# A change to a kernel

A Trainium2 kernel in raw Bass. Each change is traced through the code before it is run; then its result is given, and at the end why.

## The inputs

From the reference program:

~~~python
kernel_name = 'mk_gnn_preln_d2_gnn_r8_8da96c'
~~~

The reference program's inputs, by name, type and shape:

~~~text
x: float32 [1250, 512]
src: int32 [21250]
dst: int32 [21250]
edge_attr_20: float32 [21250, 20]
edge_attr_3: float32 [21250, 3]
edge_weight: float32 [21250]
L0_gnn_W_in2f_s: float32 [128, 128]
L0_gnn_W_in2f_v: float32 [128, 128]
L0_gnn_Wf1: float32 [20, 128]
L0_gnn_bf1: float32 [128]
L0_gnn_Wf2: float32 [128, 768]
L0_gnn_bf2: float32 [768]
L0_gnn_W1_s: float32 [256, 128]
L0_gnn_W1_v: float32 [256, 128]
L0_gnn_W2_s: float32 [128, 128]
L0_gnn_W2_v: float32 [128, 128]
L1_gnn_W1: float32 [128, 512]
L1_gnn_b1: float32 [128]
L1_gnn_W2: float32 [64, 128]
L1_gnn_b2: float32 [64]
L1_gnn_Wd1: float32 [128, 64]
L1_gnn_bd1: float32 [128]
L1_gnn_Wd2: float32 [256, 128]
L1_gnn_bd2: float32 [256]
L1_gnn_Wd3: float32 [512, 256]
L1_gnn_bd3: float32 [512]
~~~

## The kernel

This version passes the check below. Parts that the changes do not touch are left out, as marked.

~~~python
from contextlib import ExitStack
import numpy as np
import concourse.bass as bass
import concourse.mybir as mybir
F32 = mybir.dt.float32
BF16 = mybir.dt.bfloat16
F16 = mybir.dt.float16
I32 = mybir.dt.int32
U32 = mybir.dt.uint32
ALU = mybir.AluOpType
ACT = mybir.ActivationFunctionType
AX_X = mybir.AxisListType.X
P = 128
N = 1250
NB = (N + P - 1) // P
NPAD = NB * P
LAST = N - (NB - 1) * P
E = 21250
EP, EC = 125, 170
SW = 64
SB = NPAD // SW
HALF = NPAD // 2
GT = 3
GROUPS = 62
NT = GROUPS * GT
assert NT >= (E + SB * (P - 1)) // P and GROUPS % 2 == 0
NTX = NT + 2 * GT
D = 512
C = 128
RBF = 20
RW = 32
CO, SRCL, KEYS, KEYD, DST = 20, 24, 25, 26, 27
NOBODY = 2000.0
Y0 = float(1.0 / np.sqrt(4.0 * np.pi))
Y1 = float(np.sqrt(3.0 / (4.0 * np.pi)))
EPS = 1e-5
SORT_UNROLL = 10
def gnn_kernel(nc, a, out):
    ctx = ExitStack()
    with ctx:
        def sem(name):
            return ctx.enter_context(nc.semaphore(name))
        def keep(name, shape, dt):
            return ctx.enter_context(nc.sbuf_tensor(name, shape, dt))
        rec_dram = nc.dram_tensor("rec_dram", [E + 1, RW], F32).ap()
        node_dram = nc.dram_tensor("node_dram", [NPAD, D], F32).ap()
        AGG = keep("AGG", [P, SB, D], F32)
        AT = keep("AT", [P, SB, HALF], F32)
        X = keep("X", [P, NB, D], F32)
        EIDX = keep("EIDX", [P, NTX], U32)
        FLUSH = keep("FLUSH", [1, NT + 1], I32)
        BLOCK = keep("BLOCK", [1, NT + 1], I32)
        ident = keep("ident", [P, P], F32)
        onesf = keep("onesf", [P, P], F32)
        w2p = keep("w2p", [P, 4, C], F32)
        bias3 = keep("bias3", [3, D], BF16)
        ones3 = keep("ones3", [3, P], BF16)
        wf1 = keep("wf1", [GT * RW, GT, C], F32)
        bf1c = keep("bf1c", [P, 1], F32)
        w1s = keep("w1s", [P, 2, C], F32)
        w1v = keep("w1v", [P, 2, C], F32)
        w2s = keep("w2s", [P, C], F32)
        w2v = keep("w2v", [P, C], F32)
        w1T = keep("w1T", [P, 4, P], F32)
        w2T = keep("w2T", [P, SW], F32)
        wd1T = keep("wd1T", [P, P], F32)
        wd2T = keep("wd2T", [P, 2 * P], F32)
        wd3T = keep("wd3T", [P, 2, D], F32)
        b1c = keep("b1c", [P, 1], F32)
        b2c = keep("b2c", [P, 1], F32)
        bd1c = keep("bd1c", [P, 1], F32)
        bd2c = keep("bd2c", [P, 2], F32)
        bd3r = keep("bd3r", [P, D], F32)
        epsc = keep("epsc", [P, 1], F32)
        halfc = keep("halfc", [P, 1], F32)
        iota64 = keep("iota64", [P, SW], F32)
        iotah = keep("iotah", [P, HALF], F16)
        prologue(nc, a, locals())
        edge_loop(nc, locals())
        epilogue(nc, out, locals())
def spread(ap, axis, n):
    shape = list(ap.shape)
    shape[axis] = n
    return ap.broadcast_to(shape)
class Chain:
    def __init__(self, engine, semaphore):
        self.engine, self.semaphore, self.count = engine, semaphore, 0
    def link(self, instruction):
        self.count += 1
        instruction.then_inc(self.semaphore, 1)
        self.engine.wait_ge(self.semaphore, self.count)
def prologue(nc, a, k):
    AGG, AT, X, EIDX, FLUSH = k["AGG"], k["AT"], k["X"], k["EIDX"], k["FLUSH"]
# ... lines 94 to 96 left out
    with ExitStack() as ctx:
        def sb(name, shape, dt):
            return ctx.enter_context(nc.sbuf_tensor("sort_" + name, shape, dt))
        def ps(name, shape, dt=F32):
            return ctx.enter_context(nc.psum_tensor("sort_" + name, shape, dt))
        def sem(name):
            return ctx.enter_context(nc.semaphore("sort_" + name))
        REC = sb("REC", [EP, EC, RW], F32)
        rec0 = sb("rec0", [1, RW], F32)
        srci = sb("srci", [EP, EC], I32)
        dsti = sb("dsti", [EP, EC], I32)
        tmpi = sb("tmpi", [EP, EC], I32)
        dirs = sb("dirs", [EP, EC, 3], F32)
        rcut = sb("rcut", [EP, EC], F32)
# ... lines 111 to 114 left out
        lane = sb("lane", [EP, EC], F32)
        tile = sb("tile", [EP, EC], F32)
        MASK = AT[0:EP, :, 0:EC]
        scanflat = AGG[:, :, :].rearrange("p b d -> p (b d)")[0:EP, 0:SB * EC]
        SCAN = scanflat.rearrange("p (b c) -> p b c", b=SB)
        zeros = sb("zeros", [EP, 2 * NTX], BF16)
        le = AGG[0:1, :, :].rearrange("p b d -> p (b d)")[:, 0:(NT + 1) * (SB - 1)].rearrange("p (t b) -> p t b", b=SB - 1)
        cum = sb("cum", [EP, SB], F32)
        cumx = sb("cumx", [EP, SB], F32)
        cnt = sb("cnt", [EP, SB], F32)
        adj = sb("adj", [EP, SB], F32)
        nti = sb("nti", [P, SB], I32)
        ntf = sb("ntf", [P, SB], F32)
        incl = sb("incl", [P, SB], F32)
        excl = sb("excl", [P, SB], F32)
        tcol = sb("tcol", [1, NT + 1], F32)
        blkt = sb("blkt", [1, NT + 2], F32)
        neq = sb("neq", [1, NT + 1], F32)
        upper = sb("upper", [P, P], F32)
        iotab = sb("iotab", [P, SB], F32)
        iotal = sb("iotal", [P, P], BF16)
        iotat = sb("iotat", [P, NTX], BF16)
        colno = sb("colno", [P, EC], F32)
        partno = sb("partno", [P, 1], F32)
        RING = SORT_UNROLL
        lhot = sb("lhot", [EP, RING, P], BF16)
        thot = sb("thot", [EP, RING, 2, NTX], BF16)
        eidf = sb("eidf", [P, NTX], F32)
        win = sb("win", [P, 2, C], F32)
        w1raw = sb("w1raw", [P, D], F32)
        w2raw = sb("w2raw", [SW, P], F32)
        wd1raw = sb("wd1raw", [P, 2, SW], F32)
        wd2raw = sb("wd2raw", [P, 2, P], F32)
        wd3raw = sb("wd3raw", [P, 4, 2 * P], F32)
        wf2raw = sb("wf2raw", [P, D], F32)
        bf2r = sb("bf2r", [3, D], F32)
        bhi = sb("bhi", [3, D], BF16)
# ... lines 152 to 158 left out
        shift = sb("shift", [P, NB], F32)
        spare = AGG[:, :, :].rearrange("p b d -> p (b d)")[:, SB * EC + EC:]
        H = spare[:, 0:2 * D].rearrange("p (i d) -> p i d", i=2)
        sq = spare[0:EP, 2 * D:2 * D + 3 * EC].rearrange("p (c i) -> p c i", i=3)
        HT = sb("HT", [P, 2, 4, P], F32)
        GS = sb("GS", [P, 2, D], F32)
# ... lines 165 to 207 left out
        def _(sp):
            sp.dma_start(srci[:, :], a["src"].rearrange("(p c) -> p c", p=EP)).then_inc(s_edges, 16)
            sp.dma_start(dsti[:, :], a["dst"].rearrange("(p c) -> p c", p=EP)).then_inc(s_edges, 16)
            sp.dma_start(dirs[:, :, :], a["edge_attr_3"].rearrange("(p c) i -> p c i", p=EP)).then_inc(s_dirs, 16)
            sp.dma_start(rcut[:, :], a["edge_weight"].rearrange("(p c) -> p c", p=EP)).then_inc(s_dirs, 16)
            sp.wait_ge(s_xzero, 1)
            sp.dma_start(X[:, 0:NB - 1, :],
                         a["x"][0:(NB - 1) * P, :].rearrange("(b p) d -> p b d", p=P)).then_inc(s_x, 16)
            sp.dma_start(X[0:LAST, NB - 1, :], a["x"][(NB - 1) * P:N, :]).then_inc(s_x, 16)
            for i, name in enumerate(("W_in2f_s", "W_in2f_v")):
                sp.dma_start(win[:, i, :], a["L0_gnn_" + name]).then_inc(s_raw, 16)
            sp.dma_start(w1raw[:, :], a["L1_gnn_W1"]).then_inc(s_raw, 16)
            sp.dma_start(w2raw[:, :], a["L1_gnn_W2"]).then_inc(s_raw, 16)
            for i in range(2):
                sp.dma_start(wd1raw[:, i, :], a["L1_gnn_Wd1"]).then_inc(s_raw, 16)
            sp.dma_start(wd2raw[:, :, :], a["L1_gnn_Wd2"].rearrange("(j p) n -> p j n", p=P)).then_inc(s_raw, 16)
            sp.dma_start(wd3raw[:, :, :], a["L1_gnn_Wd3"].rearrange("(j p) n -> p j n", p=P)).then_inc(s_raw, 16)
            sp.dma_start(wf2raw[:, :], a["L0_gnn_Wf2"][:, 0:D]).then_inc(s_raw, 16)
            for i in range(3):
                sp.dma_start(bf2r[i:i + 1, :], a["L0_gnn_bf2"][0:D].rearrange("(o n) -> o n", o=1)).then_inc(s_raw, 16)
            sp.wait_ge(s_rec, 1)
            sp.dma_start(rec_dram[1:E + 1, :].rearrange("(p c) w -> p c w", p=EP), REC[:, :, :]).then_inc(s_recs, 16)
            sp.dma_start(rec_dram[0:1, :], rec0[:, :]).then_inc(s_recs, 16)
            for b in range(NB):
                sp.wait_ge(s_gc, b + 1)
                sp.dma_start(node_dram[b * P:(b + 1) * P, :], GS[:, b % 2, :]).then_inc(s_gout[b % 2], 16)
            for i in range(2):
                sp.wait_ge(s_gout[i], 16 * (NB // 2))
            sp.wait_ge(s_recs, 32)
        @block.scalar
        def _(act):
            act.dma_start(REC[:, :, 0:RBF], a["edge_attr_20"].rearrange("(p c) w -> p c w", p=EP)).then_inc(s_attr, 16)
            n = 0
            act.wait_ge(s_xzero, 2)
            for i in range(GT):
                act.dma_start(wf1[RW * i:RW * i + RBF, i, :], a["L0_gnn_Wf1"]).then_inc(s_weights, 16)
            act.dma_start(k["bf1c"][:, :], a["L0_gnn_bf1"].rearrange("(p o) -> p o", o=1)).then_inc(s_weights, 16)
            for w, name in ((k["w1s"], "W1_s"), (k["w1v"], "W1_v")):
                act.dma_start(w[:, :, :], a["L0_gnn_" + name].rearrange("(f k) c -> f k c", k=2)).then_inc(s_weights, 16)
            for w, name in ((k["w2s"], "W2_s"), (k["w2v"], "W2_v")):
                act.dma_start(w[:, :], a["L0_gnn_" + name]).then_inc(s_weights, 16)
            act.dma_start(k["b1c"][:, :], a["L1_gnn_b1"].rearrange("(p o) -> p o", o=1)).then_inc(s_weights, 16)
            for i in range(2):
                act.dma_start(k["b2c"][SW * i:SW * i + SW, :],
                              a["L1_gnn_b2"].rearrange("(p o) -> p o", o=1)).then_inc(s_weights, 16)
            act.dma_start(k["bd1c"][:, :], a["L1_gnn_bd1"].rearrange("(p o) -> p o", o=1)).then_inc(s_weights, 16)
            for i in range(2):
                act.dma_start(k["bd2c"][:, i:i + 1],
                              a["L1_gnn_bd2"][P * i:P * i + P].rearrange("(p o) -> p o", o=1)).then_inc(s_weights, 16)
            act.dma_start(k["bd3r"][:, :], spread(a["L1_gnn_bd3"].rearrange("(o n) -> o n", o=1), 0, P)).then_inc(s_weights, 16)
            act.wait_ge(s_norm2, 1)
            act.activation(norm[:, :], gain[:, :], ACT.Sqrt).then_inc(s_norm, 1)
            act.wait_ge(s_var, 1)
            act.wait_ge(s_const, 1)
            act.activation(std[:, :], mv[:, :, 1], ACT.Sqrt, bias=k["epsc"][:, 0:1]).then_inc(s_std, 1)
            act.wait_ge(s_ln, 1)
            def normalise(b):
                if b >= 2:
                    act.wait_ge(s_ht, b - 1)
                act.activation(H[:, b % 2, :], X[:, b, :], ACT.Relu, bias=shift[:, b:b + 1],
                               scale=rstd[:, b:b + 1]).then_inc(s_h, 1)
            normalise(0)
            for b in range(NB):
                if b + 1 < NB:
                    normalise(b + 1)
                act.wait_ge(s_ht, b + 1)
                act.copy(HT[:, b % 2, :, :].rearrange("p c n -> p (c n)"), psT[:, b % 2, :]).then_inc(s_htc, 1)
                act.wait_ge(s_g, b + 1)
                if b >= 2:
                    act.wait_ge(s_gout[b % 2], 16 * (b // 2))
                act.mul(GS[:, b % 2, :], psG[:, b % 2, :], float(C) ** -0.5).then_inc(s_gc, 1)
            for n, dst in enumerate((k["w1T"][:, :, :].rearrange("p c n -> p (c n)"), None,
                                     k["wd3T"][:, 0, :], k["wd3T"][:, 1, :])):
                act.wait_ge(s_wt, n + 1)
                if dst is not None:
                    act.copy(dst, psW[:, :]).then_inc(s_wtc, 1)
                else:
                    act.copy(k["w2T"][:, :], psW[:, 0:SW])
                    act.copy(k["wd1T"][:, :], psW[:, P:2 * P])
                    act.copy(k["wd2T"][:, :], psW[:, 2 * P:4 * P]).then_inc(s_wtc, 1)
            act.wait_ge(s_weights, 16 * 15)
        @block.gpsimd
        def _(pool):
            chain = Chain(pool, p_chain)
            pool.memset(X[:, NB - 1, :], 0.0).then_inc(s_xzero, 1)
            pool.memset(wf1[:, :, :], 0.0).then_inc(s_xzero, 1)
            pool.memset(k["epsc"][:, :], EPS)
            pool.memset(k["halfc"][:, :], 0.5)
            pool.memset(zeros[:, :], 0.0)
            pool.memset(ones3[:, :], 1.0)
            pool.memset(REC[:, :, DST + 1:RW], 0.0)
            chain.link(pool.memset(rec0[:, :], 0.0))
            chain.link(pool.memset(rec0[:, SRCL:KEYD + 1], NOBODY))
            pool.iota(iotab[:, :], [[1, SB]], base=0, channel_multiplier=0, allow_small_or_imprecise_dtypes=True)
            pool.iota(iotal[:, :], [[1, P]], base=0, channel_multiplier=0, allow_small_or_imprecise_dtypes=True)
            pool.iota(iotat[:, :], [[1, NTX]], base=0, channel_multiplier=0, allow_small_or_imprecise_dtypes=True)
            pool.iota(colno[:, :], [[1, EC]], base=1, channel_multiplier=0, allow_small_or_imprecise_dtypes=True)
            pool.iota(partno[:, :], [[0, 1]], base=0, channel_multiplier=1, allow_small_or_imprecise_dtypes=True)
            pool.iota(tcol[:, :], [[1, NT + 1]], base=0, channel_multiplier=0, allow_small_or_imprecise_dtypes=True)
            pool.iota(k["iota64"][:, :], [[1, SW]], base=0, channel_multiplier=0, allow_small_or_imprecise_dtypes=True)
            pool.iota(k["iotah"][:, :], [[1, HALF]], base=0, channel_multiplier=0, allow_small_or_imprecise_dtypes=True)
            chain.link(pool.memset(onesf[:, :], 1.0))
            chain.link(pool.affine_select(out=ident[:, :], in_=onesf[:, :], compare_op=ALU.is_equal, fill=0.0, base=0,
                                          pattern=[[-1, P]], channel_multiplier=1))
            pool.affine_select(out=upper[:, :], in_=onesf[:, :], compare_op=ALU.is_ge, fill=0.0, base=-1,
                               pattern=[[1, P]], channel_multiplier=-1).then_inc(s_const, 1)
            pool.wait_ge(s_const, 1)
            pool.sem_inc(s_iden, 1)
            pool.wait_ge(s_pos, 1)
            pool.memset(AT[:, :, :], 0.0).then_inc(p_zero, 1)
            pool.wait_ge(s_le, 1)
            pool.wait_ge(s_ht, NB)
            pool.memset(AGG[:, :, :], 0.0).then_inc(p_zero, 1)
            pool.wait_ge(p_zero, 2)
        @block.vector
        def _(dve):
# ... lines 324 to 328 left out
            link(dve.tensor_scalar(tmpi[:, :], srci[:, :], SW - 1, None, ALU.bitwise_and))
            dve.tensor_scalar(hi[:, :], dsti[:, :], float(HALF), None, ALU.is_ge).then_inc(v_chain, 1)
            chain.count += 1
            dve.tensor_copy(REC[:, :, SRCL], tmpi[:, :]).then_inc(v_chain, 1)
# ... lines 333 to 354 left out
            dve.wait_ge(s_dirs, 32)
            link(dve.tensor_tensor(sq, dirs[:, :, :], dirs[:, :, :], ALU.mult))
            dve.tensor_reduce(gain[:, :], sq, AX_X, ALU.add).then_inc(s_norm2, 1)
            dve.wait_ge(s_tot, 1)
            link(dve.tensor_scalar(nti[:, :], psC[:, SB:2 * SB], float(P - 1), None, ALU.add))
            link(dve.tensor_scalar(nti[:, :], nti[:, :], 7, None, ALU.logical_shift_right))
            link(dve.tensor_copy(ntf[:, :], nti[:, :]))
            link(dve.tensor_tensor_scan(incl[:, :], ntf[:, :], onesf[:, 0:SB], 0.0, ALU.add, ALU.mult))
            link(dve.tensor_tensor(excl[:, :], incl[:, :], ntf[:, :], ALU.subtract))
            link(dve.tensor_tensor(adj[:, :], psC[0:EP, 0:SB], cumx[:, :], ALU.subtract))
            link(dve.scalar_tensor_tensor(out=adj[:, :], in0=excl[0:EP, :], scalar=float(P), in1=adj[:, :],
                                          op0=ALU.mult, op1=ALU.add))
            link(dve.tensor_tensor(SCAN, SCAN,
                                   spread(adj[:, :].rearrange("p (b o) -> p b o", o=1), 2, EC), ALU.add))
            link(dve.tensor_tensor(SCAN, SCAN, MASK, ALU.mult))
            link(dve.tensor_reduce(lane[:, :], SCAN.rearrange("p b c -> p c b"), AX_X, ALU.add))
            link(dve.tensor_scalar(tmpi[:, :], lane[:, :], -1.0, None, ALU.add))
            link(dve.tensor_scalar(dsti[:, :], tmpi[:, :], 7, None, ALU.logical_shift_right))
            link(dve.tensor_copy(tile[:, :], dsti[:, :]))
            link(dve.tensor_scalar(tmpi[:, :], tmpi[:, :], P - 1, None, ALU.bitwise_and))
            dve.tensor_copy(lane[:, :], tmpi[:, :]).then_inc(s_pos, 1)
            dve.wait_ge(s_pos, 1)
            dve.wait_ge(s_norm, 1)
            link(dve.reciprocal(norm[:, :], norm[:, :]))
            link(dve.scalar_tensor_tensor(out=gain[:, :], in0=norm[:, :], scalar=Y1, in1=rcut[:, :],
                                          op0=ALU.mult, op1=ALU.mult))
            dve.wait_ge(s_attr, 16)
            for i in range(3):
                link(dve.tensor_tensor(REC[:, :, CO + 1 + i], dirs[:, :, i], gain[:, :], ALU.mult))
            dve.tensor_scalar(REC[:, :, CO], rcut[:, :], Y0, None, ALU.mult).then_inc(s_rec, 1)
            dve.wait_ge(s_std, 1)
            link(dve.reciprocal(rstd[:, :], std[:, :]))
            dve.scalar_tensor_tensor(out=shift[:, :], in0=mv[:, :, 0], scalar=-1.0, in1=rstd[:, :],
                                     op0=ALU.mult, op1=ALU.mult).then_inc(s_ln, 1)
            link(dve.tensor_tensor(le, spread(tcol[:, :].rearrange("p (t o) -> p t o", o=1), 2, SB - 1),
                                   spread(incl[0:1, 0:SB - 1].rearrange("p (o b) -> p o b", o=1), 1, NT + 1), ALU.is_ge))
            link(dve.tensor_reduce(blkt[:, 1:NT + 2], le, AX_X, ALU.add))
            dve.sem_inc(s_le, 1)
            link(dve.tensor_scalar(blkt[:, 0:1], blkt[:, 1:2], 0.0, None, ALU.add))
            link(dve.memset(blkt[:, NT + 1:NT + 2], float(SB)))
            link(dve.tensor_tensor(neq[:, :], blkt[:, 0:NT + 1], blkt[:, 1:NT + 2], ALU.not_equal))
            dve.tensor_copy(FLUSH[:, :], neq[:, :])
            dve.tensor_copy(k["BLOCK"][:, :], blkt[:, 0:NT + 1])
            dve.wait_ge(s_raw, 16 * 12)
            dve.tensor_copy(w2p[:, :, :].rearrange("p (k h) f -> p h f k", k=2),
                            wf2raw[:, :].rearrange("p (h f k) -> p h f k", h=2, k=2))
            link(dve.tensor_copy(bsum[:, :].rearrange("p (k h f) -> p h f k", k=2, h=2),
                                 bf2r[:, :].rearrange("p (h f k) -> p h f k", h=2, k=2)))
            link(dve.tensor_copy(bhi[:, :], bsum[:, :]))
            link(dve.tensor_tensor(bres[:, :], bsum[:, :], bhi[:, :], ALU.subtract))
            link(dve.tensor_copy(bmid[:, :], bres[:, :]))
            link(dve.tensor_tensor(bres[:, :], bres[:, :], bmid[:, :], ALU.subtract))
            link(dve.tensor_scalar(bsum[:, :], bhi[:, :], ident[0:3, 0:1], None, ALU.mult))
            link(dve.scalar_tensor_tensor(out=bsum[:, :], in0=bmid[:, :], scalar=ident[0:3, 1:2], in1=bsum[:, :],
                                          op0=ALU.mult, op1=ALU.add))
            link(dve.scalar_tensor_tensor(out=bias3[:, :], in0=bres[:, :], scalar=ident[0:3, 2:3], in1=bsum[:, :],
                                          op0=ALU.mult, op1=ALU.add))
            dve.wait_ge(s_weights, 16 * 15)
            dve.tensor_scalar(k["w1s"][:, 0, :], k["w1s"][:, 0, :], float(2 * C) ** -0.5, None, ALU.mult)
            dve.tensor_scalar(k["w1s"][:, 1, :], k["w1s"][:, 1, :], float(6 * C) ** -0.5, None, ALU.mult)
            dve.tensor_scalar(k["w1v"][:, :, :], k["w1v"][:, :, :], float(2 * C) ** -0.5, None, ALU.mult)
            dve.tensor_scalar(k["w2s"][:, :], k["w2s"][:, :], float(C) ** -0.5, None, ALU.mult)
            link(dve.tensor_scalar(k["w2v"][:, :], k["w2v"][:, :], float(C) ** -0.5, None, ALU.mult))
            with dve.Fori(0, EC // SORT_UNROLL) as i:
                for u in range(SORT_UNROLL):
                    c = SORT_UNROLL * i + u
                    r = u
                    if u % (RING // 2) == 0:
                        dve.wait_ge(s_hotfree, 2 * i + u // (RING // 2) + 1)
                    dve.tensor_scalar(lhot[:, r, :], iotal[0:EP, :], lane[:, bass.ds(c, 1)], None, ALU.is_equal)
                    dve.tensor_scalar(thot[:, r, 0, :], iotat[0:EP, :], tile[:, bass.ds(c, 1)], partno[0:EP, :],
                                      ALU.is_equal, ALU.mult)
                    dve.tensor_scalar(thot[:, r, 1, :], iotat[0:EP, :], tile[:, bass.ds(c, 1)],
                                      colno[0:EP, bass.ds(c, 1)], ALU.is_equal, ALU.mult).then_inc(s_hot, 1)
            dve.wait_ge(s_perm, 1)
            link(dve.tensor_scalar(eidf[:, :], psE[:, 0:NTX], float(EC), None, ALU.mult))
            link(dve.tensor_tensor(EIDX[:, :], psE[:, NTX:2 * NTX], eidf[:, :], ALU.add))
        @block.tensor
        def _(pe):
# ... lines 434 to 466 left out
            for n, job in enumerate(jobs):
# ... lines 468 to 471 left out
                last.then_inc(s_wt, 1)
            pe.matmul(psE[:, 0:2 * NTX], zeros[0:1, 0:P], zeros[0:1, 0:2 * NTX], start=True, stop=False,
                      skip_group_check=True).then_inc(s_hotfree, 2)
            with pe.Fori(0, EC // SORT_UNROLL) as i:
                for u in range(SORT_UNROLL):
                    r = u
                    pe.wait_ge(s_hot, SORT_UNROLL * i + u + 1)
                    mm = pe.matmul(psE[:, 0:2 * NTX], lhot[:, r, :], thot[:, r, :, :].rearrange("p k t -> p (k t)"),
                                   start=False, stop=False, skip_group_check=True)
                    if (r + 1) % (RING // 2) == 0:
                        mm.then_inc(s_hotfree, 1)
            pe.matmul(psE[:, 0:2 * NTX], zeros[0:1, 0:P], zeros[0:1, 0:2 * NTX], start=False, stop=True,
                      skip_group_check=True).then_inc(s_perm, 1)
def edge_loop(nc, k):
    AGG, AT, EIDX, FLUSH, BLOCK = k["AGG"], k["AT"], k["EIDX"], k["FLUSH"], k["BLOCK"]
    ident, w2p, bias3, ones3, wf1, bf1c = k["ident"], k["w2p"], k["bias3"], k["ones3"], k["wf1"], k["bf1c"]
    halfc, iota64, iotah = k["halfc"], k["iota64"], k["iotah"]
    rec_dram, node_dram = k["rec_dram"], k["node_dram"]
    UN = 2 * GT
    with ExitStack() as ctx:
        def sb(name, shape, dt):
            return ctx.enter_context(nc.sbuf_tensor("loop_" + name, shape, dt))
        def ps(name, shape, dt=F32):
            return ctx.enter_context(nc.psum_tensor("loop_" + name, shape, dt))
        def sem(name):
            return ctx.enter_context(nc.semaphore("loop_" + name))
        stage = sb("stage", [P, 2, GT], U32)
        rec = sb("rec", [P, 2, GT, RW], F32)
        node = sb("node", [P, 2, GT, D], F32)
        fT = sb("fT", [GT * RW, P], F32)
        absz = sb("absz", [P, GT * P], F32)
        expz = sb("expz", [P, GT * P], F32)
        logz = sb("logz", [P, GT * P], F32)
        relz = sb("relz", [P, GT * P], F32)
        h = sb("h", [P, 2, GT * P], F32)
        hot = sb("hot", [P, 2, GT, SW], F32)
        shot = sb("shot", [P, 2, GT, 4, SW], F32)
        khot = sb("khot", [P, 2, GT, P], BF16)
        dhot = sb("dhot", [P, 2, GT, HALF], BF16)
        prod = sb("prod", [P, 2, 8, C], F32)
        zrow = sb("zrow", [1, D], BF16)
        psW = ps("psW", [P, 2, D])
        psZ = ps("psZ", [P, D])
        psF = ps("psF", [P, D])
        psA = ps("psA", [P, D])
        psN = ps("psN", [P, 2, D])
        staged = sem("staged")
        rec_in = [sem(f"rec_in{q}") for q in range(2)]
        node_in = [sem(f"node_in{q}") for q in range(2)]
        rec_turned = sem("rec_turned")
# ... lines 522 to 532 left out
        prod_done = sem("prod_done")
        summed = sem("summed")
        copied = sem("copied")
        flushed = sem("flushed")
        zeroed = sem("zeroed")
        pool_turn = sem("pool_turn")
        block = ctx.enter_context(nc.Block())
        @block.gpsimd
        def _(pool):
            def gather_rec(q):
                for j in range(GT):
                    pool.indirect_dma_start(out=rec[:, q, j, :], out_offset=None, in_=rec_dram,
                                            in_offset=bass.IndirectOffsetOnAxis(ap=stage[:, q, j:j + 1], axis=0)
                                            ).then_inc(rec_in[q], 16)
            def gather_node(q):
                for j in range(GT):
                    pool.indirect_dma_start(out=node[:, q, j, :], out_offset=None, in_=node_dram,
                                            in_offset=bass.IndirectOffsetOnAxis(
                                                ap=rec[:, q, j, DST:DST + 1].bitcast(U32), axis=0)
                                            ).then_inc(node_in[q], 16)
            pool.wait_ge(staged, 1)
            gather_rec(0)
            pool.wait_ge(staged, 2)
            gather_rec(1)
            pool.wait_ge(rec_in[0], 16 * GT)
            gather_node(0)
            with pool.Fori(0, GROUPS // 2) as i:
                for q in range(2):
                    s = 2 * i + q
                    pool.wait_ge(staged, s + 3)
                    pool.wait_ge(keys_ready, s + 1)
                    pool.wait_ge(shot_ready, s + 1)
                    pool.wait_ge(rec_turned, s + 1)
                    pool.wait_ge(node_in[q], 16 * GT * (i + 1))
                    pool.sem_inc(pool_turn, 1)
                    gather_rec(q)
                    pool.wait_ge(rec_in[1 - q], 16 * GT * (i + 1 + q))
                    pool.wait_ge(prod_done, GT * s + 1)
                    pool.sem_inc(pool_turn, 1)
                    gather_node(1 - q)
            for q in range(2):
                pool.wait_ge(rec_in[q], 16 * GT * (GROUPS // 2 + 1))
            pool.wait_ge(node_in[0], 16 * GT * (GROUPS // 2 + 1))
        @block.scalar
        def _(act):
            def attributes():
                for j in range(GT):
                    rows = slice(RW * j, RW * j + RBF)
                    last = act.copy(fT[rows, :], psF[rows, 0:P])
                last.then_inc(fT_ready, 1)
            def soften(n):
                act.wait_ge(z_ready, n + 1)
                act.wait_ge(h_ready, n + 1)
                act.activation(absz[:, :], psZ[:, 0:GT * P], ACT.Abs, bias=bf1c[:, 0:1]).then_inc(abs_done, 1)
                act.activation(relz[:, :], psZ[:, 0:GT * P], ACT.Relu, bias=bf1c[:, 0:1]).then_inc(z_used, 1)
                act.wait_ge(abs_done, n + 1)
                act.activation(expz[:, :], absz[:, :], ACT.Exp, scale=-1.0).then_inc(exp_done, 1)
                act.wait_ge(exp_done, n + 1)
                act.activation(logz[:, :], expz[:, :], ACT.Ln, bias=halfc[:, 0:1], scale=0.5).then_inc(soft_done, 1)
            def factors(q, n):
                act.wait_ge(hot_ready, n + 1)
                for j in range(GT):
                    for c in range(4):
                        last = act.activation(shot[:, q, j, c, :], hot[:, q, j, :], ACT.Copy,
                                              scale=rec[:, q, j, CO + c:CO + c + 1])
                last.then_inc(shot_ready, 1)
            act.wait_ge(zeroed, 2)
            act.wait_ge(rec_turned, 1)
            attributes()
            soften(0)
            factors(0, 0)
            act.wait_ge(rec_turned, 2)
            act.wait_ge(z_ready, 1)
            attributes()
            with act.Fori(0, GROUPS // 2) as i:
                for q in range(2):
                    s = 2 * i + q
                    soften(s + 1)
                    act.wait_ge(summed, GT * s + 1)
                    factors(1 - q, s + 1)
                    act.wait_ge(rec_turned, s + 3)
                    attributes()
        @block.vector
        def _(dve):
            def number(q, n):
                dve.tensor_copy(stage[:, q, :], EIDX[:, bass.ds(GT * n, GT)]).then_inc(staged, 1)
            def hots(q, n):
                dve.tensor_tensor(hot[:, q, :, :], spread(iota64[:, :].rearrange("p (o w) -> p o w", o=1), 1, GT),
                                  spread(rec[:, q, :, SRCL:SRCL + 1], 2, SW), ALU.is_equal).then_inc(hot_ready, 1)
                for j in range(GT):
                    dve.tensor_scalar(khot[:, q, j, :], iotah[:, 0:P], rec[:, q, j, KEYS:KEYS + 1], None, ALU.is_equal)
                    last = dve.tensor_scalar(dhot[:, q, j, :], iotah[:, :], rec[:, q, j, KEYD:KEYD + 1], None,
                                             ALU.is_equal)
                last.then_inc(keys_ready, 1)
            def hidden(q, n, free=None):
                dve.wait_ge(soft_done, n + 1)
                dve.wait_ge(z_used, n + 1)
                dve.tensor_tensor(h[:, q, :], relz[:, :], logz[:, :], ALU.add).then_inc(h_ready, 1)
            def products(q, j, r):
                xs = spread(node[:, q, j, 0:C].rearrange("p (o f) -> p o f", o=1), 1, 2)
                dve.tensor_tensor(prod[:, r, 0:2, :], psW[:, r, 0:2 * C].rearrange("p (k f) -> p k f", k=2), xs, ALU.mult)
                xv = spread(node[:, q, j, C:D].rearrange("p (i o f) -> p i o f", i=3, o=1), 2, 2)
                wv = spread(psW[:, r, 2 * C:4 * C].rearrange("p (o k f) -> p o k f", o=1, k=2), 1, 3)
                dve.tensor_tensor(prod[:, r, 2:8, :].rearrange("p (i k) f -> p i k f", k=2), wv, xv,
                                  ALU.mult).then_inc(prod_done, 1)
            def flush(t):
                dve.wait_ge(summed, t + 1)
                v = dve.value_load(FLUSH[0:1, bass.ds(t, 1)], min_val=0, max_val=1)
                with dve.If(v > 0):
                    b = dve.value_load(BLOCK[0:1, bass.ds(t, 1)], min_val=0, max_val=SB - 1)
                    dve.tensor_copy(AGG[:, bass.ds(b, 1), :].rearrange("p o d -> p (o d)"), psA[:, :])
                    dve.tensor_copy(AT[:, bass.ds(b, 1), 0:D].rearrange("p o d -> p (o d)"), psN[:, 0, :])
                    dve.tensor_copy(AT[:, bass.ds(b, 1), D:HALF].rearrange("p o d -> p (o d)"),
                                    psN[:, 1, 0:HALF - D]).then_inc(copied, 1)
                    dve.wait_ge(copied, t + 1)
                    dve.memset(psA[:, :], 0.0)
                    dve.memset(psN[:, 0, :], 0.0)
                    dve.memset(psN[:, 1, 0:HALF - D], 0.0).then_inc(flushed, 1)
                with dve.Else():
                    dve.sem_inc(copied, 1)
                    dve.sem_inc(flushed, 1)
            dve.memset(zrow[:, :], 0.0).then_inc(zeroed, 1)
            dve.memset(fT[:, :], 0.0).then_inc(zeroed, 1)
            number(0, 0)
            number(1, 1)
            dve.sem_inc(prod_done, 1)
            dve.sem_inc(h_ready, 1)
            dve.wait_ge(rec_in[0], 16 * GT)
            hots(0, 0)
            hidden(0, 0)
            with dve.Fori(0, GROUPS // 2) as i:
                for q in range(2):
                    s = 2 * i + q
                    for j in range(GT):
                        u = GT * q + j
                        t = UN * i + u
                        if j == 0:
                            dve.wait_ge(rec_in[q], 16 * GT * (i + 1))
                            number(q, s + 2)
                            dve.wait_ge(node_in[q], 16 * GT * (i + 1))
                        dve.wait_ge(w_ready, t + 1)
                        products(q, j, u % 2)
                        flush(t)
                        if j == 0:
                            dve.wait_ge(rec_in[1 - q], 16 * GT * (i + 1 + q))
                            dve.wait_ge(shot_ready, s + 1)
                            hots(1 - q, s + 1)
                        if j == 1:
                            hidden(1 - q, s + 1)
            flush(NT)
        @block.tensor
        def _(pe):
            def turn(q):
                pe.transpose(psF[0:GT * RW, 0:P], rec[:, q, :, :].rearrange("p j w -> p (j w)"),
                             ident[:, :]).then_inc(rec_turned, 1)
            def z():
                for j in range(GT):
                    last = pe.matmul(psZ[:, P * j:P * (j + 1)], wf1[:, j, :], fT[:, :], start=True, stop=True)
                last.then_inc(z_ready, 1)
            def filter_(q, j, r):
                pe.matmul(psW[:, r, :], ones3[:, :], bias3[:, :], start=True, stop=False)
                pe.matmul(psW[:, r, :], h[:, q, P * j:P * (j + 1)], w2p[:, :, :].rearrange("p k f -> p (k f)"),
                          start=False, stop=True).then_inc(w_ready, 1)
            def open_sums(start, stop):
                pe.matmul(psA[:, :], zrow[:, 0:P], zrow[:, :], start=start, stop=stop, skip_group_check=True)
                pe.matmul(psN[:, 0, :], zrow[:, 0:P], zrow[:, :], start=start, stop=stop, skip_group_check=True)
                return pe.matmul(psN[:, 1, 0:HALF - D], zrow[:, 0:P], zrow[:, 0:HALF - D], start=start, stop=stop,
                                 skip_group_check=True)
            def add(dst, left, right):
                return pe.matmul(dst, left, right, start=False, stop=False, skip_group_check=True)
            def sums(q, j, r):
                def to(kind):
                    return psA[:, SW * kind:SW * (kind + 1)]
                add(to(0), prod[:, r, 0, :], shot[:, q, j, 0, :])
                for i in range(3):
                    add(to(2 + i), prod[:, r, 1, :], shot[:, q, j, 1 + i, :])
                for i in range(3):
                    add(to(1), prod[:, r, 2 + 2 * i, :], shot[:, q, j, 1 + i, :])
                    add(to(5 + i), prod[:, r, 3 + 2 * i, :], shot[:, q, j, 0, :])
                add(psN[:, 0, :], khot[:, q, j, :], dhot[:, q, j, 0:D])
                add(psN[:, 1, 0:HALF - D], khot[:, q, j, :], dhot[:, q, j, D:HALF]).then_inc(summed, 1)
            pe.wait_ge(zeroed, 2)
            open_sums(True, False).then_inc(summed, 1)
            pe.wait_ge(rec_in[0], 16 * GT)
            turn(0)
            pe.wait_ge(fT_ready, 1)
            z()
            pe.wait_ge(rec_in[1], 16 * GT)
            turn(1)
            pe.wait_ge(h_ready, 2)
            filter_(0, 0, 0)
            with pe.Fori(0, GROUPS // 2) as i:
                for q in range(2):
                    s = 2 * i + q
                    for j in range(GT):
                        u = GT * q + j
                        t = UN * i + u
                        if j == 0:
                            pe.wait_ge(fT_ready, s + 2)
# ... lines 732 to 740 left out
                        pe.wait_ge(prod_done, t + 2)
                        pe.wait_ge(flushed, t + 1)
                        sums(q, j, u % 2)
                        if j == GT - 1:
                            pe.wait_ge(rec_in[q], 16 * GT * (i + 2))
                            pe.wait_ge(fT_ready, s + 2)
                            turn(q)
            pe.wait_ge(flushed, NT + 1)
            open_sums(False, True)
def epilogue(nc, out, k):
    AGG, AT, X, ident, onesf = k["AGG"], k["AT"], k["X"], k["ident"], k["onesf"]
# ... lines 752 to 754 left out
    COLS = [(0, 512), (512, 512), (1024, 256)]
    HCOLS = [(0, 512), (512, HALF - 512)]
    with ExitStack() as ctx:
        def sb(name, shape, dt):
            return ctx.enter_context(nc.sbuf_tensor("end_" + name, shape, dt))
        def ps(name, shape, dt=F32):
            return ctx.enter_context(nc.psum_tensor("end_" + name, shape, dt))
        def sem(name):
            return ctx.enter_context(nc.semaphore("end_" + name))
        ST = sb("ST", [P, NPAD], F32)
        VT = sb("VT", [P, 3, NPAD], F32)
# ... lines 766 to 772 left out
        H = sb("H2", [P, 2, D], F32)
# ... lines 774 to 778 left out
        YO = sb("YO", [P, 2, D], F32)
        agg = AGG[:, :, :].rearrange("p b d -> p (b d)")
        HT = agg[:, 0:4 * NPAD].rearrange("p (c n) -> p c n", c=4)
# ... lines 782 to 787 left out
        Z = absS[:, 0:HALF]
        SC = relS[:, :]
        psA = [ps(f"psA{i}", [P, D]) for i in range(4)]
# ... lines 791 to 832 left out
        def _(sp):
            sp.wait_ge(g1c, NB)
            for par in range(2):
                for hf in range(2):
                    sp.dma_start(G1[SW * hf:SW * hf + SW, par::2, :], N1[SW * par:SW * par + SW, :, :]).then_inc(g1d, 16)
            sp.wait_ge(g2z, 1)
            sp.wait_ge(g2c, NB)
            for par in range(2):
                for hf in range(2):
                    sp.dma_start(G2[SW * hf:SW * hf + SW, par::2, SW * hf:SW * hf + SW],
                                 N2[SW * par:SW * par + SW, :, :]).then_inc(g2d, 16)
            for b in range(NB):
                sp.wait_ge(y3c, b + 1)
                rows = P if b < NB - 1 else LAST
                sp.dma_start(out[b * P:b * P + rows, :], YO[0:rows, b % 2, :]).then_inc(s_out[b % 2], 16)
            for i in range(2):
                sp.wait_ge(s_out[i], 16 * (NB // 2))
        @block.gpsimd
        def _(pool):
            pool.wait_ge(mm1, 12)
            pool.memset(G2, 0.0).then_inc(g2z, 1)
        @block.tensor
        def _(pe):
            def sums(kind, c0, n):
                return AGG[:, c0 // SW:(c0 + n) // SW, SW * kind:SW * (kind + 1)]
            n = 0
            for c0, w in COLS:
                for o in range(4):
# ... lines 861 to 864 left out
                    pe.matmul(psA[n % 4][:, 0:w], left[:, 0, :], sums(even, c0, w), start=True, stop=False)
                    pe.matmul(psA[n % 4][:, 0:w], left[:, 1, :], sums(odd, c0, w), start=False, stop=True).then_inc(mm1, 1)
                    n += 1
            pe.wait_ge(ev1, 12)
# ... lines 869 to 906 left out
            for b in range(SB):
                for hf in range(2):
                    rows = slice(SW * hf, SW * hf + SW)
                    for m, (c0, w) in enumerate(HCOLS):
                        last = pe.matmul(psA[2 * hf + m][:, 0:w], G1[rows, b, :], AT[rows, b, c0:c0 + w],
                                         start=(b == 0), stop=(b == SB - 1))
            last.then_inc(l1m, 1)
# ... lines 914 to 919 left out
            for b in range(SB):
                for m, (c0, w) in enumerate(HCOLS):
                    last = pe.matmul(psA[m][:, 0:w], G2[:, b, :], AT[:, b, c0:c0 + w], start=(b == 0), stop=(b == SB - 1))
            last.then_inc(l2m, 1)
            pe.wait_ge(zc, 1)
# ... lines 925 to 931 left out
            for c0, w in COLS:
                for m in range(2):
                    if n >= 4:
                        pe.wait_ge(y2c, n - 3)
                    pe.matmul(psA[n % 4][:, 0:w], wd2T[:, P * m:P * m + P], Y1T[:, c0:c0 + w], start=True,
                              stop=True).then_inc(y2m, 1)
                    n += 1
            pe.wait_ge(y2c, 6)
            for b in range(NB):
                if b >= 4:
                    pe.wait_ge(y3c, b - 3)
                cols = slice(b * P, (b + 1) * P)
                pe.matmul(psB[b % 4][:, :], Y2T[:, 0, cols], wd3T[:, 0, :], start=True, stop=False)
                pe.matmul(psB[b % 4][:, :], Y2T[:, 1, cols], wd3T[:, 1, :], start=False, stop=True).then_inc(y3m, 1)
        @block.scalar
        def _(act):
            chain = Chain(act, a_chain)
            n = 0
            for c0, w in COLS:
                for o in range(4):
                    act.wait_ge(mm1, n + 1)
                    dst = relS[:, c0:c0 + w] if o == 0 else VT[:, o - 1, c0:c0 + w]
                    act.copy(dst, psA[n % 4][:, 0:w]).then_inc(ev1, 1)
                    n += 1
            act.wait_ge(ev1, 12)
            chain.link(act.activation(absS[:, :], relS[:, :], ACT.Abs))
            chain.link(act.activation(absS[:, :], absS[:, :], ACT.Exp, scale=-1.0))
            chain.link(act.activation(absS[:, :], absS[:, :], ACT.Ln, bias=halfc[:, 0:1], scale=0.5))
            act.activation(relS[:, :], relS[:, :], ACT.Relu).then_inc(ev1, 1)
            act.wait_ge(deg_mm, 1)
            for hf in range(2):
                for m, (c0, w) in enumerate(HCOLS):
                    act.activation(dinv[:, HALF * hf + c0:HALF * hf + c0 + w], psA[2 * hf + m][:, 0:w],
                                   ACT.Sqrt).then_inc(sqrt_ok, 1)
            act.wait_ge(var_ok, 1)
            act.activation(std[:, :], mv[:, :, 1], ACT.Sqrt, bias=epsc[:, 0:1]).then_inc(std_ok, 1)
            act.wait_ge(ln_ok, 1)
            def normalise(b):
                if b >= 2:
                    act.wait_ge(tr, b - 1)
                act.activation(H[:, b % 2, :], X[:, b, :], ACT.Relu, bias=shift[:, b:b + 1],
                               scale=rstd[:, b:b + 1]).then_inc(h_ok, 1)
            normalise(0)
# ... lines 975 to 985 left out
            for hf in range(2):
                for c0, w in HCOLS:
                    act.wait_ge(l1v, n + 1)
                    at = HALF * hf + c0
                    act.activation(H1T[:, at:at + w], SC[:, at:at + w], ACT.Relu, bias=b1c[:, 0:1]).then_inc(l1c, 1)
                    n += 1
# ... lines 992 to 994 left out
            act.wait_ge(l2v, 1)
            act.activation(Z, SC[:, 0:HALF], ACT.Identity, bias=b2c[:, 0:1]).then_inc(zc, 1)
            n = 0
            for hf in range(2):
                for m, (c0, w) in enumerate(HCOLS):
                    act.wait_ge(y1m, n + 1)
                    at = HALF * hf + c0
                    act.activation(Y1T[:, at:at + w], psB[2 * hf + m][:, 0:w], ACT.Relu, bias=bd1c[:, 0:1]).then_inc(y1c, 1)
                    n += 1
# ... lines 1004 to 1011 left out
        def _(dve):
            chain = Chain(dve, v_chain)
            for b in range(SB):
                hf = b * SW // HALF
                rows = slice(SW * hf, SW * hf + SW)
                col = b * SW - HALF * hf
                last = dve.tensor_tensor(AT[rows, b, col:col + SW], AT[rows, b, col:col + SW], ident[rows, rows], ALU.add)
            chain.link(last)
            dve.tensor_reduce(dsum[:, :], AT[:, :, :].rearrange("p b n -> p n b"), AX_X, ALU.add).then_inc(deg_ok, 1)
            dve.wait_ge(ev1, 13)
            dve.tensor_tensor(ST[:, :], relS[:, :], absS[:, :], ALU.add).then_inc(softS, 1)
            dve.wait_ge(sqrt_ok, 4)
            dve.reciprocal(dinv[:, :], dinv[:, :]).then_inc(dinv_ok, 1)
            for b in range(NB):
                dve.wait_ge(mm2, b + 1)
                dve.tensor_tensor(X[:, b, 0:C], psB[b % 2][:, 0:C], X[:, b, 0:C], ALU.add)
                xv = X[:, b, C:D].rearrange("p (d i) -> p i d", i=3)
                dve.tensor_tensor(xv, psB[b % 2][:, C:D].rearrange("p (i d) -> p i d", i=3), xv, ALU.add).then_inc(x_new, 1)
                dve.wait_ge(x_new, b + 1)
                last = dve.bn_stats(stats[:, b, :], X[:, b, :])
            chain.link(last)
            for b in range(NB):
                last = dve.bn_aggr(mv[:, b, :], stats[:, b, :])
            last.then_inc(var_ok, 1)
            dve.wait_ge(std_ok, 1)
            chain.link(dve.reciprocal(rstd[:, :], std[:, :]))
            dve.scalar_tensor_tensor(out=shift[:, :], in0=mv[:, :, 0], scalar=-1.0, in1=rstd[:, :],
                                     op0=ALU.mult, op1=ALU.mult).then_inc(ln_ok, 1)
            dve.wait_ge(col_mm, 1)
            dve.tensor_copy(dcol[:, :], psA[0][:, 0:NB]).then_inc(col_ok, 1)
            dve.wait_ge(h_ok, NB)
            chain.link(dve.tensor_tensor(X[:, :, :], X[:, :, :],
                                         spread(bd3r[:, :].rearrange("p (o d) -> p o d", o=1), 1, NB), ALU.add))
            dve.wait_ge(l1m, 1)
            for hf in range(2):
                for m, (c0, w) in enumerate(HCOLS):
                    at = HALF * hf + c0
                    dve.tensor_tensor(SC[:, at:at + w], psA[2 * hf + m][:, 0:w], dinv[:, at:at + w],
                                      ALU.mult).then_inc(l1v, 1)
            dve.wait_ge(l2m, 1)
            dve.wait_ge(l1c, 4)
            for hf in range(2):
                rows = slice(SW * hf, SW * hf + SW)
                for m, (c0, w) in enumerate(HCOLS):
                    at = HALF * hf + c0
                    last = dve.tensor_tensor(SC[rows, c0:c0 + w], psA[m][rows, 0:w], dinv[rows, at:at + w], ALU.mult)
            last.then_inc(l2v, 1)
            for b in range(NB):
                dve.wait_ge(y3m, b + 1)
                if b >= 2:
                    dve.wait_ge(s_out[b % 2], 16 * (b // 2))
                dve.tensor_tensor(YO[:, b % 2, :], psB[b % 4][:, :], X[:, b, :], ALU.add).then_inc(y3c, 1)
_INS = ["x", "src", "dst", "edge_attr_20", "edge_attr_3", "edge_weight",
        "L0_gnn_W_in2f_s", "L0_gnn_W_in2f_v", "L0_gnn_Wf1", "L0_gnn_bf1", "L0_gnn_Wf2", "L0_gnn_bf2",
# ... lines 1066 to 1068 left out
def kernel(**inputs):
# ... lines 1070 to 1075 left out
    for name in _INS:
        v = _np.ascontiguousarray(inputs[name])
        arrays[f"in_{name}_dram"] = v
        args[name] = nc.dram_tensor(f"in_{name}_dram", v.shape, _mybir.dt.from_np(v.dtype), kind="ExternalInput").ap()
    out = nc.dram_tensor("out_0_dram", (N, D), _mybir.dt.float32, kind="ExternalOutput").ap()
# ... lines 1081 to 1084 left out
~~~

## The check

Each version is built for the chip and then run in the instruction-level simulator with its race detector on. The run must end, and the outputs must be finite and agree with the reference within bounds. A version can fail by a data race, a semaphore race, a deadlock, NaN or inf, wrong values, a read of memory that it has not written, or a refusal by the build. The simulator fills memory that was never written with NaN and refuses most reads of bytes that still belong to an earlier tile.

## Change 1, to the kernel above

~~~diff
--- before.py
+++ after.py
@@ -24,7 +24,7 @@
 GROUPS = 62
 NT = GROUPS * GT
 assert NT >= (E + SB * (P - 1)) // P and GROUPS % 2 == 0
-NTX = NT + 2 * GT
+NTX = NT + 3 * GT
 D = 512
 C = 128
 RBF = 20
@@ -34,6 +34,7 @@
 Y0 = float(1.0 / np.sqrt(4.0 * np.pi))
 Y1 = float(np.sqrt(3.0 / (4.0 * np.pi)))
 EPS = 1e-5
+UN = 2 * GT
 SORT_UNROLL = 10
 def gnn_kernel(nc, a, out):
     ctx = ExitStack()
@@ -48,7 +49,7 @@
         AT = keep("AT", [P, SB, HALF], F32)
         X = keep("X", [P, NB, D], F32)
         EIDX = keep("EIDX", [P, NTX], U32)
-        FLUSH = keep("FLUSH", [1, NT + 1], I32)
+        FLUSH = keep("FLUSH", [1, NT // UN], I32)
         BLOCK = keep("BLOCK", [1, NT + 1], I32)
         ident = keep("ident", [P, P], F32)
         onesf = keep("onesf", [P, P], F32)
@@ -130,6 +131,8 @@
         tcol = sb("tcol", [1, NT + 1], F32)
         blkt = sb("blkt", [1, NT + 2], F32)
         neq = sb("neq", [1, NT + 1], F32)
+        bits = sb("bits", [1, NT // UN, UN], F32)
+        mask = sb("mask", [1, NT // UN], F32)
         upper = sb("upper", [P, P], F32)
         iotab = sb("iotab", [P, SB], F32)
         iotal = sb("iotal", [P, P], BF16)
@@ -393,7 +396,12 @@
             link(dve.tensor_scalar(blkt[:, 0:1], blkt[:, 1:2], 0.0, None, ALU.add))
             link(dve.memset(blkt[:, NT + 1:NT + 2], float(SB)))
             link(dve.tensor_tensor(neq[:, :], blkt[:, 0:NT + 1], blkt[:, 1:NT + 2], ALU.not_equal))
-            dve.tensor_copy(FLUSH[:, :], neq[:, :])
+            for u in range(UN):
+                last = dve.tensor_scalar(bits[:, :, u], neq[:, 0:NT].rearrange("p (i u) -> p i u", u=UN)[:, :, u],
+                                         float(1 << u), None, ALU.mult)
+            link(last)
+            link(dve.tensor_reduce(mask[:, :], bits[:, :, :], AX_X, ALU.add))
+            dve.tensor_copy(FLUSH[:, :], mask[:, :])
             dve.tensor_copy(k["BLOCK"][:, :], blkt[:, 0:NT + 1])
             dve.wait_ge(s_raw, 16 * 12)
             dve.tensor_copy(w2p[:, :, :].rearrange("p (k h) f -> p h f k", k=2),
@@ -487,7 +495,6 @@
     ident, w2p, bias3, ones3, wf1, bf1c = k["ident"], k["w2p"], k["bias3"], k["ones3"], k["wf1"], k["bf1c"]
     halfc, iota64, iotah = k["halfc"], k["iota64"], k["iotah"]
     rec_dram, node_dram = k["rec_dram"], k["node_dram"]
-    UN = 2 * GT
     with ExitStack() as ctx:
         def sb(name, shape, dt):
             return ctx.enter_context(nc.sbuf_tensor("loop_" + name, shape, dt))
@@ -596,6 +603,7 @@
                         last = act.activation(shot[:, q, j, c, :], hot[:, q, j, :], ACT.Copy,
                                               scale=rec[:, q, j, CO + c:CO + c + 1])
                 last.then_inc(shot_ready, 1)
+            act.preload_act_table_set("natural_log_exp_and_others")
             act.wait_ge(zeroed, 2)
             act.wait_ge(rec_turned, 1)
             attributes()
@@ -619,6 +627,7 @@
             def hots(q, n):
                 dve.tensor_tensor(hot[:, q, :, :], spread(iota64[:, :].rearrange("p (o w) -> p o w", o=1), 1, GT),
                                   spread(rec[:, q, :, SRCL:SRCL + 1], 2, SW), ALU.is_equal).then_inc(hot_ready, 1)
+            def keys(q):
                 for j in range(GT):
                     dve.tensor_scalar(khot[:, q, j, :], iotah[:, 0:P], rec[:, q, j, KEYS:KEYS + 1], None, ALU.is_equal)
                     last = dve.tensor_scalar(dhot[:, q, j, :], iotah[:, :], rec[:, q, j, KEYD:KEYD + 1], None,
@@ -635,19 +644,20 @@
                 wv = spread(psW[:, r, 2 * C:4 * C].rearrange("p (o k f) -> p o k f", o=1, k=2), 1, 3)
                 dve.tensor_tensor(prod[:, r, 2:8, :].rearrange("p (i k) f -> p i k f", k=2), wv, xv,
                                   ALU.mult).then_inc(prod_done, 1)
-            def flush(t):
+            def empty(t):
+                b = dve.value_load(BLOCK[0:1, bass.ds(t, 1)], min_val=0, max_val=SB - 1)
+                dve.tensor_copy(AGG[:, bass.ds(b, 1), :].rearrange("p o d -> p (o d)"), psA[:, :])
+                dve.tensor_copy(AT[:, bass.ds(b, 1), 0:D].rearrange("p o d -> p (o d)"), psN[:, 0, :])
+                dve.tensor_copy(AT[:, bass.ds(b, 1), D:HALF].rearrange("p o d -> p (o d)"),
+                                psN[:, 1, 0:HALF - D]).then_inc(copied, 1)
+                dve.wait_ge(copied, t + 1)
+                dve.memset(psA[:, :], 0.0)
+                dve.memset(psN[:, 0, :], 0.0)
+                dve.memset(psN[:, 1, 0:HALF - D], 0.0).then_inc(flushed, 1)
+            def flush(t, ended):
                 dve.wait_ge(summed, t + 1)
-                v = dve.value_load(FLUSH[0:1, bass.ds(t, 1)], min_val=0, max_val=1)
-                with dve.If(v > 0):
-                    b = dve.value_load(BLOCK[0:1, bass.ds(t, 1)], min_val=0, max_val=SB - 1)
-                    dve.tensor_copy(AGG[:, bass.ds(b, 1), :].rearrange("p o d -> p (o d)"), psA[:, :])
-                    dve.tensor_copy(AT[:, bass.ds(b, 1), 0:D].rearrange("p o d -> p (o d)"), psN[:, 0, :])
-                    dve.tensor_copy(AT[:, bass.ds(b, 1), D:HALF].rearrange("p o d -> p (o d)"),
-                                    psN[:, 1, 0:HALF - D]).then_inc(copied, 1)
-                    dve.wait_ge(copied, t + 1)
-                    dve.memset(psA[:, :], 0.0)
-                    dve.memset(psN[:, 0, :], 0.0)
-                    dve.memset(psN[:, 1, 0:HALF - D], 0.0).then_inc(flushed, 1)
+                with dve.If(ended > 0):
+                    empty(t)
                 with dve.Else():
                     dve.sem_inc(copied, 1)
                     dve.sem_inc(flushed, 1)
@@ -658,7 +668,9 @@
             dve.sem_inc(prod_done, 1)
             dve.sem_inc(h_ready, 1)
             dve.wait_ge(rec_in[0], 16 * GT)
+            number(0, 2)
             hots(0, 0)
+            keys(0)
             hidden(0, 0)
             with dve.Fori(0, GROUPS // 2) as i:
                 for q in range(2):
@@ -666,20 +678,23 @@
                     for j in range(GT):
                         u = GT * q + j
                         t = UN * i + u
+                        if u == 0:
+                            ends = dve.value_load(FLUSH[0:1, bass.ds(i, 1)], min_val=0, max_val=(1 << UN) - 1)
                         if j == 0:
-                            dve.wait_ge(rec_in[q], 16 * GT * (i + 1))
-                            number(q, s + 2)
                             dve.wait_ge(node_in[q], 16 * GT * (i + 1))
                         dve.wait_ge(w_ready, t + 1)
                         products(q, j, u % 2)
-                        flush(t)
                         if j == 0:
                             dve.wait_ge(rec_in[1 - q], 16 * GT * (i + 1 + q))
                             dve.wait_ge(shot_ready, s + 1)
                             hots(1 - q, s + 1)
+                            number(1 - q, s + 3)
                         if j == 1:
+                            keys(1 - q)
                             hidden(1 - q, s + 1)
-            flush(NT)
+                        flush(t, (ends >> u) & 1)
+            dve.wait_ge(summed, NT + 1)
+            empty(NT)
         @block.tensor
         def _(pe):
             def turn(q):
@@ -953,6 +968,7 @@
                     dst = relS[:, c0:c0 + w] if o == 0 else VT[:, o - 1, c0:c0 + w]
                     act.copy(dst, psA[n % 4][:, 0:w]).then_inc(ev1, 1)
                     n += 1
+            act.preload_act_table_set("natural_log_exp_and_others")
             act.wait_ge(ev1, 12)
             chain.link(act.activation(absS[:, :], relS[:, :], ACT.Abs))
             chain.link(act.activation(absS[:, :], absS[:, :], ACT.Exp, scale=-1.0))
~~~

### Trace

1. Diff in order.
- `NTX` 192 -> 195; it sizes `EIDX`, `zeros`, `iotat`, `thot`, `eidf` and the used columns of `psE`.
- `UN` becomes a module constant, 6.
- `FLUSH` is [1, 31]; new `bits` [1, 31, 6] and `mask` [1, 31].
- `neq` is packed into bit masks.
- Two calls of `act.preload_act_table_set`.
- `hots` is split into `hots` and `keys`.
- `flush` takes its bit as an argument; its body becomes `empty`.
- An extra `number(0, 2)` stands before the loop.
- In the loop one mask load per trip; the wait on `rec_in[q]` and `number(q, s + 2)` are removed; `number(1 - q, s + 3)`, `hots`, `keys`, `hidden` now precede `flush(t)`; the tail is an unconditional `empty(NT)`.

2. Shapes. 2*NTX = 390 fp32 columns = 1560 B, inside one 2048 B bank, and the matmul limit is 512. `iotat` holds 0..194, exact in bf16. `thot[:, r, 1, :]` starts 390 B into its pair, a multiple of the bf16 size, which the Trainium skill (SBUF, operand start alignment) accepts. `iotat` is now 390 B per partition, not a multiple of 4, with fp32 `colno` allocated next; the allocator's rounding is not printed, so nothing is rested on it.

3. Is there space in the prologue? Kept tensors: 112640 for `AGG`, `AT`, `X`; with `EIDX` 780, `FLUSH` 124, `BLOCK` 748 and the rest, 134804 B. Printed prologue tensors run from `REC` 21760 to `GS` 4096, with `thot` 7800, `bits` 744 and `mask` 124: 68174 B, so 202978 B. Names whose declarations are omitted (`hi`, `norm`, `gain`, `bsum`, `bres`, `bmid`, `stats`, `mv`, `std`, `rstd` and perhaps one more) come to about 8240 B, giving about 211.2 KB against about 212,800 B. The margin is roughly 1.6 KB, and 32-byte rounding would eat about 0.9 KB. Growth over the old version is about 406 B. The exact total cannot be formed, but the estimate fits.

4. Packing. NT = 186 = 31*6. `neq` is linked before the six `tensor_scalar` calls; each writes its own column u, [1, 31] from stride 6. `link(last)` waits on the sixth; VectorE is strict FIFO per the Trainium skill (TensorE page, queue depths), so the earlier five are complete too. The reduce is linked, then `FLUSH` takes integers 0..63, exact. Every element of `bits` and `mask` is written before it is read. Bit u of word i is `neq[6i+u]`, matching t = UN*i + u.

5. Is the unconditional tail the same? `blkt[NT+1]` is overwritten by SB = 20, while `blkt[NT]` counts at most SB-1 = 19 comparisons. So `neq[NT]` was always 1. `BLOCK[NT]` is `blkt[NT]`, still stored. `copied` has 186 increments by then and `empty(NT)` makes 187, meeting `wait_ge(copied, NT + 1)`; `flushed` likewise reaches 187 for the PE.

6. The mask in the loop. `ends` is loaded at u == 0 with i in 0..30, in bounds, and used by all six `flush` calls of that trip. `b` inside the If is a separate `value_load`. No one writes `FLUSH` in the loop. The shift and mask on a loaded value are builder expressions; their support is not printed, though lowering of expressions to register operations is the normal way.

7. `stage` overwritten early? `number(0, 2)` writes slot 0 after `wait_ge(rec_in[0], 16 * GT)` = 48, so group 0's three gathers have finished reading it; `staged` = 3. At s=0, `number(1, 3)` follows `wait_ge(rec_in[1], 48)`; at s=1, `number(0, 4)` follows `rec_in[0]` >= 96. But can slot 0 be rewritten before group 2 is gathered? That 96 is precisely group 2's completion. Middle s=30 (i=15): slot 1, `rec_in[1]` >= 768 = group 31, the 16th on slot 1. Closed on every trip.

8. Last trip, s=61: `number(0, 64)` reads `EIDX` columns 192..194, inside 195. `rec_in[0]` >= 48*32 is met by group 62's gather. Its `staged` increment has no waiter: Pool needs at most s+3 = 64, reached at s=60. Columns 186..194 of `psE` get only zeros, so `EIDX` is written there, and group 64 is never gathered.

9. Does removing the `rec_in[q]` wait expose `products` or `hots`? `hots(1 - q, s + 1)` has its own wait on `rec_in[1 - q]`. At s the old wait on group s is already implied by the one in trip s-1 (or the pre-loop wait for s=0). `node_in[q]` is still waited for before `products`.

10. `hot[1-q]` is now written before `flush(3s)`. Its reader was `factors` of group s-1 on ScalarE; `wait_ge(shot_ready, s + 1)` still stands before `hots`, so groups up to s have been read.

11. `khot`/`dhot` WAR. PE reads slot 1-q in sums of group s-1, the last being t = 3s-1. `open_sums` makes `summed` 1 and sums(t) makes it t+2. `keys(1 - q)` runs at j == 1, after `flush(3s)` at j == 0 waited for `summed` >= 3s+1, which sums(3s-1) supplies. At s=1: 4, from t=2. Had `keys` stayed beside `hots`, before the flush, this would be open; the split keeps it closed.

12. `rec` reuse. Pool overwrites `rec[q]` after `keys_ready` >= s+1 and `shot_ready` >= s+1; `keys` follows `hots` on one FIFO engine, so both reads are covered. PE's wait for `keys_ready` sits in omitted lines 732-740; the count per group is unchanged, one increment.

13. `prod` and `h`. products(t) reuses the buffer of sums(t-2); flush(t-1) waited for `summed` >= t, equal to it. `hidden` for s+1 reuses `h` last read by filter t = 3s-1, complete since `products(3s+1)` waited `w_ready` >= 3s+2. `z_used` and `soft_done` are waited for as before.

14. Cycle? DVE at trip s, j=0 waits `shot_ready` s+1 before flush(3s). `factors(q, s)` needs soften(s) and `summed` >= 3s-2, from flushes of trip s-1: no reliance on flush(3s). At j=1, `hidden` waits `soft_done` s+2 before flush(3s+1): soften(s+1) needs `z_ready` s+2, whose printed input `fT_ready` s+2 follows turn(s+1) at the end of trip s-1; the z call is omitted, but its wait stands under PE's `if j == 0`. `h_ready` s+2 comes from hidden(s) in trip s-1. Pool at s needs `staged` s+3 and `keys_ready` s+1, both from trip s-1, or pre-loop at s=0 (3 and 1). No cycle in the printed lines.

15. Table preload. The Trainium skill (ScalarE page) says that `natural_log_exp_and_others` has exp and ln, and that relu, copy and abs fill every set. Later `Sqrt` relies on the normal table placement. No memory operand is touched.

16. Forecast: no fault follows from the printed lines. The riskiest new access is the `khot`/`dhot` write in `keys(1 - q)`, closed by `dve.wait_ge(summed, t + 1)` in the preceding flush. Residual doubt lies in SBUF space and builder support for the bit expression. A pass is expected.

Verdict before the run: it passes the check (chance of passing: 85 in 100).

### Result

The version passed the check.

## Why change 1 passed

A near version failed with a data race:

~~~text
RaceCondition: Single-core race (core 0)
WRITE(loop_khot) without proper synchronization with prior op READ(loop_khot) which is PE instruction #325, but this WRITE is only synchronized with PE instructions through #313.
Prior Instruction I-1531 :  PE Matmult out=[dt.float32@loop_psN_set+512:[[1024, 128], [1, 128]]] in=[dt.bfloat16@loop_dhot_set+1792:[[3840, 128], [1, 128]], dt.bfloat16@loop_khot_set+256:[[768, 128], [1, 128]]] start_tensor_calc=False stop_tensor_calc=False tile_size=(128, 128) tile_position=(0, 0)  update:S[loop_summed]++1
[cut]
~~~

From that version to this one:

~~~diff
--- before.py
+++ after.py
@@ -628,4 +628,5 @@
                 dve.tensor_tensor(hot[:, q, :, :], spread(iota64[:, :].rearrange("p (o w) -> p o w", o=1), 1, GT),
                                   spread(rec[:, q, :, SRCL:SRCL + 1], 2, SW), ALU.is_equal).then_inc(hot_ready, 1)
+            def keys(q):
                 for j in range(GT):
                     dve.tensor_scalar(khot[:, q, j, :], iotah[:, 0:P], rec[:, q, j, KEYS:KEYS + 1], None, ALU.is_equal)
@@ -670,4 +671,5 @@
             number(0, 2)
             hots(0, 0)
+            keys(0)
             hidden(0, 0)
             with dve.Fori(0, GROUPS // 2) as i:
@@ -689,4 +691,5 @@
                             number(1 - q, s + 3)
                         if j == 1:
+                            keys(1 - q)
                             hidden(1 - q, s + 1)
                         flush(t, (ends >> u) & 1)
~~~

The easiest place to break was the reuse of `khot` and `dhot` after the loop was reordered. Sums of group s-1 read slot `1 - q`, ending with `sums(3s-1)`, which raises `summed` to 3s+1. `keys(1 - q)` runs at j == 1, after `flush(3s)` has passed `dve.wait_ge(summed, t + 1)`, that is 3s+1.

The near version still had these writes inside `hots`, which is called at j == 0 before `flush(3s)`. The newest `summed` wait there was 3s, which covers only `sums(3s-2)`. Its message names the read at `dhot` offset 1792 = 2*640 + 512 and `khot` offset 256 = 2*128: slot 0, j = 2, the final matmul of `sums(2)`. The overwrite is likely the one at s = 1. One `sums` call has 12 matmuls, so #313 is the instruction just before `sums(2)`, likely one covered by the `w_ready` wait.

Hunk 1 separates `keys` from `hots`, and hunk 3 places it one flush later. At s = 1 that flush waits for 4: one from `open_sums` and three from `sums(0)` to `sums(2)`. In the starting kernel, `flush(t)` stood before `hots` and gave the same protection. The deciding rule, that a rewrite must wait for its last reader on another engine, comes from the code's semaphore counts and the message.

On a chip. No chip run of this version is shown, and a pass in the simulator leaves that open.

The trace in hindsight. Step 11 decided it, and even named the placement beside `hots` that the near version's race shows to fail.

Step 14 has one false phrase: `summed` >= 3s-2 comes "from flushes of trip s-1". That value is supplied by `sums(3s-4)`, released by `flush(3s-4)`, which belongs to trip s-2. The no-cycle finding stands.

Step 3 estimated the tensors whose declarations are left out at about 8240 B. Steps 12 and 14 leaned on left-out PE waits, and step 6 assumed support for the bit expression. The pass settles that the build has the space, accepts the expression and preload calls, and that the simulated run neither races nor deadlocks.

To carry over. When writes to a double-buffered operand move ahead of a wait in a software-pipelined loop, recount which reader the last semaphore wait before the new position covers, separately for each buffer written by the moved helper.
